# Layer-norm bias step and the two bf16 rounding copies of the query/key split moved from the vector to the scalar engine

A Trainium2 kernel in raw Bass, reviewed for correctness before it was run.

## The reference

~~~python
import numpy as np
import jax
import jax.numpy as jnp
def _softmax(x, axis=-1):
    return jax.nn.softmax(x, axis=axis)
def _gelu(x):
    return jax.nn.gelu(x, approximate=True)
def _silu(x):
    return jax.nn.silu(x)
def _sigmoid(x):
    return jax.nn.sigmoid(x)
def _layernorm(x, axis=-1, eps=1e-05):
    m = jnp.mean(x, axis=axis, keepdims=True)
    v = jnp.var(x, axis=axis, keepdims=True)
    return (x - m) / jnp.sqrt(v + eps)
def _scatter_add(tgt, idx, src, axis=0):
    return tgt.at[idx].add(src)
def _segment_sum(src, seg, n):
    return jax.ops.segment_sum(src, seg, n)
kernel_name = 'mk_adj_seq_d2_adj_r2_e0c559'
def setup_inputs(seed: int=0):
    np.random.seed(seed)
    _w = jnp.asarray
    def _rec_inputs():
        import jax
        import jax.numpy as jnp
        _gk = jax.random.key(seed)
        x = -0.0005207 + 1.001 * jax.random.normal(jax.random.fold_in(_gk, 1), (8, 1024, 128), jnp.float32)
        _w = (1.0 + jnp.arange(1024, dtype=jnp.float32)) ** (-0.5)
        _w = _w / _w.mean()
        _pij = jnp.clip(0.00195312 * _w[:, None] * _w[None, :], 0.0, 1.0)
        _a = jax.random.uniform(jax.random.fold_in(_gk, 2), (8, 1024, 1024)) < _pij
        adj = _a.astype(jnp.int32)
        return (x, adj)
    x, adj = _rec_inputs()
    def _L0_gnn_setup():
        import jax, jax.numpy as jnp
        import numpy as np
        ALPHA = 0.2
        NEG = -9000000000000000.0
        EPS = 1e-05
        def _gat(h, adj, W, a, out_features):
            Wh = jnp.matmul(h, W)
            Wh1 = jnp.matmul(Wh, a[:out_features])
            Wh2 = jnp.matmul(Wh, a[out_features:])
            e = Wh1 + jnp.swapaxes(Wh2, 1, 2)
            e = jax.nn.leaky_relu(e, negative_slope=ALPHA)
            scores = jnp.where(adj > 0, e, NEG)
            att = jax.nn.softmax(scores, axis=1)
            return jnp.matmul(att, Wh)
        def _layernorm(x, g, b):
            mu = jnp.mean(x, axis=-1, keepdims=True)
            var = jnp.var(x, axis=-1, keepdims=True)
            return (x - mu) * jax.lax.rsqrt(var + EPS) * g + b
        key = jax.random.key(seed)
        ks = jax.random.split(key, 8)
        B, N, F, H = (2, 2048, 128, 512)
        x = jax.random.normal(ks[0], (B, N, F), dtype=jnp.float32)
        adj = jax.random.randint(ks[1], (B, N, N), 0, 2, dtype=jnp.int32)
        def xavier(k, shape):
            fan_in, fan_out = (shape[0], shape[1])
            lim = np.sqrt(6.0 / (fan_in + fan_out))
            return jax.random.uniform(k, shape, jnp.float32, -lim, lim)
        return {'x': x, 'adj': adj, 'W1': xavier(ks[2], (F, F)), 'a1': xavier(ks[3], (2 * F, 1)), 'W2': xavier(ks[4], (F, F)), 'a2': xavier(ks[5], (2 * F, 1)), 'w_ff1': xavier(ks[6], (F, H)), 'b_ff1': jnp.zeros((H,), jnp.float32), 'w_ff2': xavier(ks[7], (H, F)), 'b_ff2': jnp.zeros((F,), jnp.float32), 'g_ln1': jnp.ones((F,), jnp.float32), 'b_ln1': jnp.zeros((F,), jnp.float32), 'g_ln2': jnp.ones((F,), jnp.float32), 'b_ln2': jnp.zeros((F,), jnp.float32)}
    _L0_gnn_all = _L0_gnn_setup()
    _L0_gnn_in = {k: v for k, v in _L0_gnn_all.items() if k in ('W1', 'a1', 'W2', 'a2', 'w_ff1', 'b_ff1', 'w_ff2', 'b_ff2', 'g_ln1', 'b_ln1', 'g_ln2', 'b_ln2')}
    del _L0_gnn_all
    def _L1_gnn_setup():
        import jax, jax.numpy as jnp
        import numpy as np
        B, N, D = (8, 512, 128)
        H = 8
        DH = D // H
        R = 4
        FF = 512
        EPS = 1e-05
        def _lin(k, fan_in, shape):
            return jax.random.normal(k, shape, jnp.float32) * (1.0 / np.sqrt(fan_in))
        def _ln(x, g, b):
            m = x.mean(-1, keepdims=True)
            v = ((x - m) ** 2).mean(-1, keepdims=True)
            return (x - m) * jax.lax.rsqrt(v + EPS) * g + b
        key = jax.random.key(seed)
        ks = jax.random.split(key, 16)
        src = jax.random.normal(ks[0], (B, N, D), jnp.float32)
        adj_matrix = jax.random.randint(ks[1], (B, N, N), 0, 5, dtype=jnp.int32)
        Wq = _lin(ks[2], D, (D, D))
        bq = jnp.zeros((D,), jnp.float32)
        Wk = _lin(ks[3], D, (D, D))
        bk = jnp.zeros((D,), jnp.float32)
        Wv = _lin(ks[4], D, (R, D, D))
        bv = jnp.zeros((R, D), jnp.float32)
        Wo = _lin(ks[5], D, (D, D))
        bo = jnp.zeros((D,), jnp.float32)
        W1 = _lin(ks[6], D, (D, FF))
        b1 = jnp.zeros((FF,), jnp.float32)
        W2 = _lin(ks[7], FF, (FF, D))
        b2 = jnp.zeros((D,), jnp.float32)
        g1 = jnp.ones((D,), jnp.float32)
        beta1 = jnp.zeros((D,), jnp.float32)
        g2 = jnp.ones((D,), jnp.float32)
        beta2 = jnp.zeros((D,), jnp.float32)
        return dict(src=src, adj_matrix=adj_matrix, Wq=Wq, bq=bq, Wk=Wk, bk=bk, Wv=Wv, bv=bv, Wo=Wo, bo=bo, W1=W1, b1=b1, W2=W2, b2=b2, g1=g1, beta1=beta1, g2=g2, beta2=beta2)
    _L1_gnn_all = _L1_gnn_setup()
    _L1_gnn_in = {k: v for k, v in _L1_gnn_all.items() if k in ('Wq', 'bq', 'Wk', 'bk', 'Wv', 'bv', 'Wo', 'bo', 'W1', 'b1', 'W2', 'b2', 'g1', 'beta1', 'g2', 'beta2')}
    del _L1_gnn_all
    return {'x': x, 'adj': adj, 'L0_gnn_W1': _L0_gnn_in['W1'], 'L0_gnn_a1': _L0_gnn_in['a1'], 'L0_gnn_W2': _L0_gnn_in['W2'], 'L0_gnn_a2': _L0_gnn_in['a2'], 'L0_gnn_w_ff1': _L0_gnn_in['w_ff1'], 'L0_gnn_b_ff1': _L0_gnn_in['b_ff1'], 'L0_gnn_w_ff2': _L0_gnn_in['w_ff2'], 'L0_gnn_b_ff2': _L0_gnn_in['b_ff2'], 'L0_gnn_g_ln1': _L0_gnn_in['g_ln1'], 'L0_gnn_b_ln1': _L0_gnn_in['b_ln1'], 'L0_gnn_g_ln2': _L0_gnn_in['g_ln2'], 'L0_gnn_b_ln2': _L0_gnn_in['b_ln2'], 'L1_gnn_Wq': _L1_gnn_in['Wq'], 'L1_gnn_bq': _L1_gnn_in['bq'], 'L1_gnn_Wk': _L1_gnn_in['Wk'], 'L1_gnn_bk': _L1_gnn_in['bk'], 'L1_gnn_Wv': _L1_gnn_in['Wv'], 'L1_gnn_bv': _L1_gnn_in['bv'], 'L1_gnn_Wo': _L1_gnn_in['Wo'], 'L1_gnn_bo': _L1_gnn_in['bo'], 'L1_gnn_W1': _L1_gnn_in['W1'], 'L1_gnn_b1': _L1_gnn_in['b1'], 'L1_gnn_W2': _L1_gnn_in['W2'], 'L1_gnn_b2': _L1_gnn_in['b2'], 'L1_gnn_g1': _L1_gnn_in['g1'], 'L1_gnn_beta1': _L1_gnn_in['beta1'], 'L1_gnn_g2': _L1_gnn_in['g2'], 'L1_gnn_beta2': _L1_gnn_in['beta2']}
def reference(x, adj, L0_gnn_W1, L0_gnn_a1, L0_gnn_W2, L0_gnn_a2, L0_gnn_w_ff1, L0_gnn_b_ff1, L0_gnn_w_ff2, L0_gnn_b_ff2, L0_gnn_g_ln1, L0_gnn_b_ln1, L0_gnn_g_ln2, L0_gnn_b_ln2, L1_gnn_Wq, L1_gnn_bq, L1_gnn_Wk, L1_gnn_bk, L1_gnn_Wv, L1_gnn_bv, L1_gnn_Wo, L1_gnn_bo, L1_gnn_W1, L1_gnn_b1, L1_gnn_W2, L1_gnn_b2, L1_gnn_g1, L1_gnn_beta1, L1_gnn_g2, L1_gnn_beta2):
    import jax
    import jax.numpy as jnp
    def _L0_gnn_ref(x, adj, W1, a1, W2, a2, w_ff1, b_ff1, w_ff2, b_ff2, g_ln1, b_ln1, g_ln2, b_ln2):
        import jax, jax.numpy as jnp
        import numpy as np
        ALPHA = 0.2
        NEG = -9000000000000000.0
        EPS = 1e-05
        def _gat(h, adj, W, a, out_features):
            Wh = jnp.matmul(h, W)
            Wh1 = jnp.matmul(Wh, a[:out_features])
            Wh2 = jnp.matmul(Wh, a[out_features:])
            e = Wh1 + jnp.swapaxes(Wh2, 1, 2)
            e = jax.nn.leaky_relu(e, negative_slope=ALPHA)
            scores = jnp.where(adj > 0, e, NEG)
            att = jax.nn.softmax(scores, axis=1)
            return jnp.matmul(att, Wh)
        def _layernorm(x, g, b):
            mu = jnp.mean(x, axis=-1, keepdims=True)
            var = jnp.var(x, axis=-1, keepdims=True)
            return (x - mu) * jax.lax.rsqrt(var + EPS) * g + b
        Fout = W1.shape[1]
        residual = x
        h = _gat(x, adj, W1, a1, Fout)
        h = _gat(h, adj, W2, a2, W2.shape[1])
        h = _layernorm(residual + h, g_ln1, b_ln1)
        residual2 = h
        ff = jnp.matmul(jax.nn.relu(jnp.matmul(h, w_ff1) + b_ff1), w_ff2) + b_ff2
        return _layernorm(residual2 + ff, g_ln2, b_ln2)
    def _L1_gnn_ref(src, adj_matrix, Wq, bq, Wk, bk, Wv, bv, Wo, bo, W1, b1, W2, b2, g1, beta1, g2, beta2):
        import jax, jax.numpy as jnp
        import numpy as np
        B, N, D = (8, 512, 128)
        H = 8
        DH = D // H
        R = 4
        FF = 512
        EPS = 1e-05
        def _lin(k, fan_in, shape):
            return jax.random.normal(k, shape, jnp.float32) * (1.0 / np.sqrt(fan_in))
        def _ln(x, g, b):
            m = x.mean(-1, keepdims=True)
            v = ((x - m) ** 2).mean(-1, keepdims=True)
            return (x - m) * jax.lax.rsqrt(v + EPS) * g + b
        Bb, Nn, Dm = src.shape
        h, dh = (H, Dm // H)
        q = (src @ Wq + bq).reshape(Bb, Nn, h, dh).transpose(0, 2, 1, 3)
        k = (src @ Wk + bk).reshape(Bb, Nn, h, dh).transpose(0, 2, 1, 3)
        scores = jnp.einsum('bhid,bhjd->bhij', q, k) / np.sqrt(dh)
        attn = jax.nn.softmax(scores, axis=-1)
        out = jnp.zeros_like(q)
        for r in range(Wv.shape[0]):
            v_r = (src @ Wv[r] + bv[r]).reshape(Bb, Nn, h, dh).transpose(0, 2, 1, 3)
            mask = (adj_matrix == r)[:, None]
            out = out + jnp.einsum('bhij,bhjd->bhid', attn * mask, v_r)
        attn_out = out.transpose(0, 2, 1, 3).reshape(Bb, Nn, Dm) @ Wo + bo
        x = _ln(src + attn_out, g1, beta1)
        ff = jax.nn.gelu(x @ W1 + b1, approximate=False) @ W2 + b2
        return _ln(x + ff, g2, beta2)
    x = _L0_gnn_ref(x, adj, L0_gnn_W1, L0_gnn_a1, L0_gnn_W2, L0_gnn_a2, L0_gnn_w_ff1, L0_gnn_b_ff1, L0_gnn_w_ff2, L0_gnn_b_ff2, L0_gnn_g_ln1, L0_gnn_b_ln1, L0_gnn_g_ln2, L0_gnn_b_ln2)
    x = _L1_gnn_ref(x, adj, L1_gnn_Wq, L1_gnn_bq, L1_gnn_Wk, L1_gnn_bk, L1_gnn_Wv, L1_gnn_bv, L1_gnn_Wo, L1_gnn_bo, L1_gnn_W1, L1_gnn_b1, L1_gnn_W2, L1_gnn_b2, L1_gnn_g1, L1_gnn_beta1, L1_gnn_g2, L1_gnn_beta2)
    return x
_drawn_inputs = setup_inputs
def setup_inputs(seed=0):
    import zlib
    import numpy as np
    out = dict(_drawn_inputs(seed))
    spreads = {'L0_gnn_b_ff1': (0.0, 0.1),
     'L0_gnn_b_ff2': (0.0, 0.1),
     'L0_gnn_g_ln1': (1.0, 0.2),
     'L0_gnn_b_ln1': (0.0, 0.1),
     'L0_gnn_g_ln2': (1.0, 0.2),
     'L0_gnn_b_ln2': (0.0, 0.1),
     'L1_gnn_bq': (0.0, 0.8),
     'L1_gnn_bk': (0.0, 0.8),
     'L1_gnn_bv': (0.0, 0.1),
     'L1_gnn_bo': (0.0, 0.1),
     'L1_gnn_b1': (0.0, 0.1),
     'L1_gnn_b2': (0.0, 0.1),
     'L1_gnn_g1': (1.0, 0.2),
     'L1_gnn_beta1': (0.0, 0.1),
     'L1_gnn_g2': (1.0, 0.2),
     'L1_gnn_beta2': (0.0, 0.1)}
    factors = {}
    for name, (base, spread) in spreads.items():
        noise = np.random.default_rng([zlib.crc32(name.encode()), seed]).standard_normal(out[name].shape)
        drawn = base * np.exp(spread * noise) if base else spread * noise
        out[name] = jnp.asarray(drawn.astype(out[name].dtype))
    for name, factor in factors.items():
        out[name] = (out[name] * factor).astype(out[name].dtype)
    return out
~~~

## The kernel before

This version passed the check below.

Parts that the change does not touch are left out, as marked.

~~~python
import concourse.bass as bass
from concourse import mybir
from contextlib import ExitStack
F32 = mybir.dt.float32
BF16 = mybir.dt.bfloat16
I32 = mybir.dt.int32
U8 = mybir.dt.uint8
ALU = mybir.AluOpType
ACT = mybir.ActivationFunctionType
AX = mybir.AxisListType
P = 128
B, N, F = 8, 1024, 128
HID = 512
NH, DH = 8, 16
VW = DH + 1
NT = N // P
HALF = 512
NHALF = N // HALF
HC = HID // P
EPS = 1e-5
FAR = 2.0 ** 100
QK_PIECES = [(0, 0), (0, 1), (1, 0), (1, 1), (0, 2), (2, 0)]
KROWS = 16 * len(QK_PIECES)
CROWS = 3
SROWS = KROWS + CROWS
STEPS = NT * NHALF * 2
COLS = {}
# ... lines 28 to 32 left out
NCOLS = sum(n for _, n in COLS.values())
def bank_plan():
    def ln(i):
        return [("xc", i, 0), ("xc", i, 1), ("var", i), ("bc", i, 0), ("bc", i, 1)]
    def ff(i):
# ... lines 38 to 55 left out
def build(nc, xT, adjT, gwt, mats, wv, wo, cols, bv, outT):
    nc.disable_value_cache = True
    ctx = ExitStack()
    with ctx:
        def sb(name, shape, dt=F32):
            return ctx.enter_context(nc.sbuf_tensor(name, shape, dt))
        def ps(name, shape, dt=F32):
            return ctx.enter_context(nc.psum_tensor(name, shape, dt))
        MAT = sb("MAT", [P, mats.shape[1]])
# ... lines 65 to 75 left out
        WV = sb("WV", [P, 2, P])
        WO = sb("WO", [P, 2, P])
        COL = sb("COL", [P, NCOLS])
        BQ4 = sb("BQ4", [P, 1])
        BVD = sb("BVD", [P, 2, P])
        WREP = sb("WREP", [P, 2, P])
        WX = sb("WX", [P, 2, P + 1])
        CEN = sb("CEN", [P, P])
        MEAN = sb("MEAN", [P, P])
        SEL = sb("SEL", [P, 4])
        IDF = sb("IDF", [P, P])
        POW = sb("POW", [P, NT])
        IDB = sb("IDB", [P, P], BF16)
        HALFN = sb("HALFN", [P, 1])
        WVX = sb("WVX", [P, 3, P])
        BVX = sb("BVX", [P, 3, P])
        def col(name, c=0):
            return COL[:, COLS[name][0] + c:COLS[name][0] + c + 1]
        QS = sb("QS", [P, NH, N], BF16)
        KS = sb("KS", [P, NH, N], BF16)
        VV = sb("VV", [P, NT * 2 * NH * VW + 32])
        V4 = VV[:, 0:NT * 2 * NH * VW].rearrange("p (t w h d) -> p t w h d", t=NT, w=2, h=NH)
        M1 = sb("M1", [P, NT, N], U8)
        MX = sb("MX", [P, 2, NT, 4])
        MNEG = sb("MNEG", [P, 2, NT, 4])
        MR = sb("MR", [P, 2, NT, 4])
        CM = sb("CM", [P, 2, NT, CROWS, 4], BF16)
        CR = sb("CR", [CROWS * 4, N], BF16)
        PT = sb("PT", [P, 3, 4, HALF])
        PM = sb("PM", [P, 2, 4, HALF])
        U = sb("U", [P, 4, HALF])
        RES = sb("RES", [P, N])
        FLAG = sb("FLAG", [P, 1], I32)
        VC = sb("VC", [P, 3, 4, 32])
        XB = PT[:, 2, 1, 0:P]
        AR = PT[:, 2, 0, :].bitcast(I32)
        MK, BELOW = PT[:, 1, 0:3, :], PT[:, 1, 3, :]
        GWT = PT[:, 1, 0, 0:2 * P].rearrange("p (k f) -> p k f", k=2)
        WVR = PT[:, 0, 0, :].rearrange("p (r f) -> p r f", r=4)
        BV = PT[:, 0, 1, :].rearrange("p (r f) -> p r f", r=4)
        AREP = PT[:, 0, 2, 0:2 * P].rearrange("p (k f) -> p k f", k=2)
        ZERO = PT[:, 0, 3, 0:P]
        XT = sb("XT", [P, N])
        AM = sb("AM", [P, N], I32)
        AN = sb("AN", [P, N], I32)
        NM = sb("NM", [P, NT, N], BF16)
        WH = sb("WH", [P, NT, P + 1])
        WHS = sb("WHS", [P, 4, P])
        LMIN = sb("LMIN", [P, NT])
        ESUM = sb("ESUM", [P, NT])
        ERCP = sb("ERCP", [P, NT])
        LP = [sb(f"LP{i}", [P, 2, HALF]) for i in range(5)]
        SN = sb("SN", [P, N])
# ... lines 129 to 131 left out
        QP = sb("QP", [P, 2, 3, N], BF16)
        RCP = sb("RCP", [P, 16, 4])
        CHK = sb("CHK", [P, NT])
        FMAX = sb("FMAX", [P, 1])
        AREAS = {}
# ... lines 137 to 146 left out
        QK = AREAS["pre"][0].rearrange("p (w a) n -> p w (a n)", w=2)
        OT = AREAS["post"][3]
        SEEN = PT[:, 0, 0, :].bitcast(BF16)
# ... lines 150 to 156 left out
        def sem(name, n=1):
            sems[name] = ctx.enter_context(nc.semaphore(name))
# ... lines 159 to 181 left out
        w_in = ctx.enter_context(nc.semaphore("w_in"))
        made = ctx.enter_context(nc.semaphore("made"))
        dmade = ctx.enter_context(nc.semaphore("dmade"))
        flag_seen = ctx.enter_context(nc.semaphore("flag_seen"))
        tile_there = ctx.enter_context(nc.semaphore("tile_there"))
        lp_seen = ctx.enter_context(nc.semaphore("lp_seen"))
        wo_zero = ctx.enter_context(nc.semaphore("wo_zero"))
        pmade = ctx.enter_context(nc.semaphore("pmade"))
        prep_full = ctx.enter_context(nc.semaphore("prep_full"))
        AHEAD = {"r_done"}
        def graph_of(g, shift):
            return g[0], g[1] + shift
        def is_graph(g, number):
            return isinstance(g[0], int) and g[0] + g[1] == number
        def is_first(g):
            return is_graph(g, 0)
        def at(name, b, n):
# ... lines 199 to 204 left out
        def bank_full(b, key):
            part, i, n = plan[key]
            return at(f"{part}_full{i}", b, n + 1)
        def bank_read(b, key):
            part, i, n = plan[key]
            return at(f"{part}_free{i}", b, n + 1)
# ... lines 211 to 214 left out
        def bank(key):
            part, i, _ = plan[key]
            return {"gat": ms[0:2], "pre": [ms[2], pv], "val": ms[0:2], "post": ms[0:2]}[part][i]
        def hs(half):
            return slice(half * HALF, (half + 1) * HALF)
        def at_step(name, step, n):
# ... lines 221 to 226 left out
        MAX_TICKS = NH * NT
        FLAG_TICK = 54
        M1_TICKS = [5, 10, 15, 21, 26, 34, 39, 44]
        NM_TICKS = [7, 12, 17, 23, 28, 36, 41, 50]
        ATT = 4 * NT
# ... lines 232 to 237 left out
        NW = 5 + NH
        block = ctx.enter_context(nc.Block())
        VAL, HEAD, LN, FF, GAT, QKV, SPLIT = NT // 2 + 1, 11, 9, 20, 9 + NT, 4, 8
# ... lines 241 to 263 left out
        def _(sp):
# ... lines 265 to 272 left out
            def load_x(b, first):
                if not first:
                    sp.wait_ge(*bank_read(graph_of(b, -1), ("gout", 1, 1)))
                sp.dma_start(XT[:, :], xT[b[0] + b[1]]).then_inc(sems["x_in"], 16)
            def load_am(b, t, first):
# ... lines 278 to 285 left out
            def stack(b, g):
                for piece, ready in ((0, "p1_ready"), (1, "p2_ready"), (2, "p3_ready")):
                    for w, dst in enumerate((QS, KS)):
                        sp.wait_ge(*at(ready, b, w + 1))
                        for slot, pair in enumerate(QK_PIECES):
                            if pair[w] == piece:
                                sp.dma_start(dst[slot * DH:(slot + 1) * DH, 4 * g:4 * g + 4, :],
                                             QP[64 * g:64 * g + 64, w, piece, :]).then_inc(sems[f"stack_in{g}"], 16)
            def negated_maxima(b, g):
                sp.wait_ge(*at("ct_read", b, g + 1))
# ... lines 296 to 300 left out
            def post(b, in_loop):
                yield from idle(HEAD + 2 * LN + FF)
                sp.wait_ge(*at("post_ln", b, 4))
                sp.dma_start(outT[b[0] + b[1]], OT).then_inc(sems["out_done"], 16)
            def pre(b, has_post):
                yield from idle(2 * LN + FF + QKV + SPLIT)
# ... lines 307 to 343 left out
        def _(pool):
# ... lines 345 to 360 left out
            def ln(b, i, part):
                yield from idle(4)
                pool.wait_ge(*bank_read(b, ("var", i)))
                FA, SQ, XC, YT, HT, VE, RS = AREAS[part]
                nc.gpsimd.tensor_tensor(RS, VE, POW[:, :], ALU.pow).then_inc(sems[part + "_rs"], 1)
# ... lines 366 to 380 left out
            def make_m1(b, t, has_post):
                if t == 0 and has_post:
                    pool.wait_ge(*at("u_done", b, 0))
                pool.wait_ge(*at("am_in", b, 16 * (t + 1)))
                pool.sem_inc(tile_there, 1)
                nc.gpsimd.tensor_scalar(M1[:, t, :], AM[:, :], 1.0, None, ALU.is_equal).then_inc(sems["m1_ready"], 1)
            def make_nm(b, t):
                if t == 0:
# ... lines 389 to 392 left out
            def main(b, has_post, has_pre, has_gat):
                side = layers_of((gat, pre, val, post), b, has_post, has_pre)
                for tick in range(MAX_TICKS):
                    if tick in M1_TICKS:
                        make_m1(b, M1_TICKS.index(tick), has_post)
                    if has_gat and tick in NM_TICKS:
                        make_nm(graph_of(b, 2), NM_TICKS.index(tick))
                    next(side, None)
                rest(side)
            rest(pre((0, 0), False))
# ... lines 403 to 409 left out
        def _(act):
            act.sem_inc(sems["r_done"], 1)
            act.wait_ge(w_in, 16 * NW)
            act.wait_ge(dmade, 15)
            nc.scalar.mul(BQ4[:, :], col("bq"), 0.25).then_inc(made, 1)
            act.wait_ge(made, 1)
            for k, name in enumerate(("a1s", "a2s")):
                act.wait_ge(pmade, 11)
                nc.scalar.activation(AREP[:, k, :], ZERO, ACT.Identity, bias=col(name)).then_inc(made, 1)
            for k in range(2):
                act.wait_ge(prep_full, k + 1)
                nc.scalar.mul(WREP[:, k, :], st[k][:, 0, 0:P], -1.0).then_inc(made, 1)
                nc.scalar.mul(WX[:, k, P:P + 1], st[k][:, 1, 0:1], -0.8).then_inc(made, 1)
                nc.scalar.copy(WX[:, k, 0:P], gW[k]).then_inc(made, 1)
            def ln(b, i, part):
                FA, SQ, XC, YT, HT, VE, RS = AREAS[part]
                yield
                for half in range(2):
                    key = ("xc", i, half)
                    act.wait_ge(*bank_full(b, key))
                    nc.scalar.copy(XC[:, half, :], bank(key)[:, :])
                    nc.scalar.activation(SQ[:, half, :], bank(key)[:, :], ACT.Square).then_inc(free(key), 1)
                    yield
                yield from idle(LN - 3)
            def ff(b, i, part, func, bias):
                FA = AREAS[part][0]
                for half in range(2):
                    yield
                    for c in range(HC):
                        key = ("f1", i, half, c)
                        act.wait_ge(*bank_full(b, key))
                        nc.scalar.activation(FA[:, c, :], bank(key)[:, :], func, bias=col(bias, c)).then_inc(free(key), 1)
                        yield from idle(2)
                    yield
            def keep_input(b, before):
                if before is not None:
                    act.wait_ge(*bank_read(before, ("wo", 1)))
                act.wait_ge(*at("pre_ln", b, 4))
                nc.scalar.copy(RES[:, :], X2[:, :]).then_inc(sems["res_ready"], 1)
            def val(b, has_post, has_pre):
                if not has_post:
                    keep_input(b, None)
                yield from idle(VAL)
            def post(b, in_loop):
                yield from idle(2)
                act.wait_ge(*bank_read(b, ("sm",)))
                act.wait_ge(*at("u_done", b, 2))
                FA = AREAS["post"][0]
                for gi in range(4):
                    nc.scalar.copy(FA[:, gi, :].rearrange("p (a k) -> p a k", k=32),
                                   RCP[:, 4 * gi:4 * gi + 4, :].rearrange("p a (h o) -> p (a h) o", o=1)
                                   .to_broadcast([P, 16, 32])).then_inc(sems["rx_ready"], 1)
                    yield
                yield from idle(HEAD - 6)
                if in_loop:
                    keep_input(graph_of(b, 1), b)
                yield from ln(b, 2, "post")
                yield from ff(b, 1, "post", ACT.Gelu, "b1")
                yield from ln(b, 3, "post")
            def seen(b, t, has_post):
                act.wait_ge(*at("am_in", b, 16 * (t + 1)))
                if t == 0 and has_post:
                    act.wait_ge(*at("u_done", b, 0))
                if t >= 1 or has_post:
                    act.wait_ge(*at("am_seen", b, t))
                nc.scalar.activation(SEEN, AM[:, :], ACT.Square, bias=HALFN[:, :],
                                     accum_out=CHK[:, t:t + 1]).then_inc(sems["am_seen"], 1)
            def gat(b):
                for k in range(2):
                    yield
                    for half in range(2):
                        key = ("s", k, half)
                        act.wait_ge(*bank_full(b, key))
                        nc.scalar.mul(SN2[:, hs(half)], bank(key)[:, :], 0.2).then_inc(sems["sn_ready"], 1)
                        nc.scalar.copy(SN[:, hs(half)], bank(key)[:, :]).then_inc(free(key), 1)
                        yield
                    for w in range(3):
                        key = ("wh", k, w)
                        act.wait_ge(*bank_full(b, key))
                        n = min(3, NT - 3 * w)
                        nc.scalar.copy(WH[:, 3 * w:3 * w + n, :],
                                       bank(key)[:, 0:n * (P + 1)].rearrange("p (t f) -> p t f", t=n)).then_inc(free(key), 1)
                        if w < 2:
                            yield
                    for j in range(NT + 3):
                        t = j - 1
                        if 0 <= t < NT:
                            act.wait_ge(*at("lm_ready", b, NT * k + t + 1))
                            e = LP[t % 5][:, :, :].rearrange("p a n -> p (a n)")
                            nc.scalar.activation(e, e, ACT.Exp, scale=-1.0, bias=LMIN[:, t:t + 1],
                                                 accum_out=ESUM[:, t:t + 1]).then_inc(sems["e_ready"], 1)
                        yield
                    if k == 0:
                        for half in range(2):
                            key = ("gout", 0, half)
                            act.wait_ge(*bank_full(b, key))
                            nc.scalar.copy(H1[:, hs(half)], bank(key)[:, :]).then_inc(free(key), 1)
                    yield
            def pre(b, has_post):
                if not is_graph(b, 0) and not is_graph(b, 1):
                    act.wait_ge(*at("u_done", graph_of(b, -1), 0))
                yield from ln(b, 0, "pre")
                yield from ff(b, 0, "pre", ACT.Relu, "bff1")
                yield from ln(b, 1, "pre")
                for w, half in ((0, 0), (0, 1), (1, 0), (1, 1)):
                    if half == 0:
                        yield
                    key = ("qk"[w], half)
                    act.wait_ge(*bank_full(b, key))
                    nc.scalar.activation(QK[:, w, hs(half)], bank(key)[:, :], ACT.Identity,
                                         bias=BQ4[:, :] if w == 0 else col("bk"),
                                         scale=0.25 if w == 0 else 1.0).then_inc(free(key), 1)
                    if half == 1:
                        yield
                yield from idle(SPLIT)
            def maxima_out(b, g):
                act.wait_ge(*at("ct_full", b, g + 1))
                if g == 1:
                    act.wait_ge(*at("c_in", b, 16 * CROWS))
                elif not is_first(b):
                    act.wait_ge(*at("c_in", b, 0))
                ct = (st[1][:, 0, :], pv[:, :])[g]
                nc.scalar.copy(CR[:, :], ct.bitcast(BF16)[0:CROWS * 4, :]).then_inc(sems["ct_read"], 1)
            def output_out(b, n, has_post):
                act.wait_ge(*at("p_used", b, n))
                gi = n // NT - 1
                if gi == 0 and has_post:
                    act.wait_ge(*bank_full(graph_of(b, -1), ("wo", 1)))
                nc.scalar.copy(U[:, gi, :], pv[:, :]).then_inc(sems["u_ready"], 1)
            def general_step(b, t, it, g, step):
                act.wait_ge(*at_step("r_done", step, 0))
                act.dma_start(AR, adj_t[b[0] + b[1], t, :, it, :]).then_inc(sems["r_adj"], 16)
                nc.scalar.copy(XB, RES[:, :].rearrange("p (t n) -> p t n", t=NT)[:, t, :]).then_inc(sems["r_xb"], 1)
                act.wait_ge(*at_step("r_st", step, 1))
                for pr in range(2):
                    ins = nc.scalar.activation(PT[:, 0, 2 * pr:2 * pr + 2, :], st[pr][:, :, :], ACT.Exp)
                ins.then_inc(sems["r_p"], 1)
            def main(b, has_post, has_pre, has_gat):
                side = layers_of((gat, pre, val, post), b, has_post, has_pre)
                for tick in range(MAX_TICKS):
                    if tick in M1_TICKS:
                        seen(b, M1_TICKS.index(tick), has_post)
                    if tick == MAX_TICKS // 2 + 2:
                        maxima_out(b, 0)
                    next(side, None)
                rest(side)
                act.wait_ge(*at("am_seen", b, NT))
                if has_pre:
                    act.wait_ge(*at("p3_ready", graph_of(b, 1), 2))
                side = gat_of((gat, pre, val, post), b, has_gat)
                for n in range(ATT):
                    g = n // (2 * NT)
                    if n % (2 * NT) == 0 and (g == 1 or not is_first(b)):
                        act.wait_ge(*at("u_done", b, g))
                    for pr in range(2):
# ... lines 565 to 597 left out
        def _(dve):
# ... lines 599 to 602 left out
            nc.vector.memset(HALFN[:, :], -0.5).then_inc(dmade, 1)
            dve.wait_ge(dmade, 4)
            nc.vector.memset(V4[:, :, 0, :, DH:DH + 1], 1.0).then_inc(dmade, 1)
            dve.wait_ge(w_in, 16 * NW)
            nc.vector.tensor_copy(WV[:, 0, :], WVR[:, 0, :]).then_inc(dmade, 1)
            nc.vector.tensor_copy(BVD[:, 0, :], BV[:, 0, :]).then_inc(dmade, 1)
            nc.vector.tensor_tensor(WV[:, 1, :], WVR[:, 1, :], WVR[:, 0, :], ALU.subtract).then_inc(dmade, 1)
            nc.vector.tensor_tensor(BVD[:, 1, :], BV[:, 1, :], BV[:, 0, :], ALU.subtract).then_inc(dmade, 1)
            for dst, src in ((WVX, WVR), (BVX, BV)):
                for r in range(2):
                    nc.vector.tensor_tensor(dst[:, r, :], src[:, 2 + r, :], src[:, 0, :], ALU.subtract).then_inc(dmade, 1)
                nc.vector.tensor_scalar(dst[:, 2, :], src[:, 0, :], -1.0, None, ALU.mult).then_inc(dmade, 1)
            def ln(b, i, part, g, be, dst=None):
                FA, SQ, XC, YT, HT, VE, RS = AREAS[part]
                dst = HT if dst is None else dst
                yield from idle(4)
                key = ("var", i)
                dve.wait_ge(*bank_full(b, key))
                nc.vector.tensor_scalar(VE, bank(key)[:, 0:NT], EPS, None, ALU.add).then_inc(free(key), 1)
                yield from idle(2)
                for half in range(2):
                    key = ("bc", i, half)
                    dve.wait_ge(*bank_full(b, key))
                    nc.vector.scalar_tensor_tensor(out=XC[:, half, :], in0=XC[:, half, :], scalar=col(g),
                                                   in1=bank(key)[:, :], op0=ALU.mult, op1=ALU.mult).then_inc(free(key), 1)
                    yield
                for half in range(2):
                    dve.wait_ge(*bank_read(b, ("bc", i, half)))
                    if i == 1 and half == 0 and not is_first(b):
                        dve.wait_ge(*at("res_ready", b, 0))
                    nc.vector.tensor_scalar(dst[:, hs(half)], XC[:, half, :], col(be), None, ALU.add).then_inc(
                        sems[part + "_ln"], 1)
                yield
            def ff_out(b, i, part, bias):
                FA, SQ, XC, YT, HT, VE, RS = AREAS[part]
                for half in range(2):
                    yield from idle(FF // 2 - 1)
                    key = ("f2", i, half)
                    dve.wait_ge(*bank_full(b, key))
                    nc.vector.scalar_tensor_tensor(out=YT[:, hs(half)], in0=bank(key)[:, :], scalar=col(bias),
                                                   in1=HT[:, hs(half)], op0=ALU.add, op1=ALU.add).then_inc(free(key), 1)
                    yield
            def val(b, has_post, has_pre):
                if has_post:
                    dve.wait_ge(*at("p_used", b, 0))
                else:
                    dve.wait_ge(dmade, 15)
                yield
                for i in range(NT // 2):
                    key = ("v", i)
                    dve.wait_ge(*bank_full(b, key))
                    for j in range(2):
                        ins = nc.vector.tensor_tensor(
                            V4[:, 2 * i + j, :, :, 0:DH].rearrange("p w h d -> p (w h) d"),
                            bank(key)[:, 256 * j:256 * (j + 1)].rearrange("p (g d) -> p g d", d=DH),
                            BVD[:, :, :].rearrange("p w (h d) -> p (w h) d", d=DH), ALU.add)
                    ins.then_inc(free(key), 1)
                    yield
            def post(b, in_loop):
# ... lines 662 to 670 left out
                    yield
                yield
                for half in range(2):
                    key = ("wo", half)
                    dve.wait_ge(*bank_full(b, key))
                    if half == 0:
                        dve.wait_ge(*at("res_ready", b, 1))
                        if not in_loop:
                            dve.wait_ge(*at("out_done", b, 0))
                    nc.vector.scalar_tensor_tensor(out=OT[:, hs(half)], in0=bank(key)[:, :], scalar=col("bo"),
                                                   in1=RES[:, hs(half)], op0=ALU.add, op1=ALU.add).then_inc(free(key), 1)
                    yield
                yield from ln(b, 2, "post", "g1", "be1")
                yield from ff_out(b, 1, "post", "b2")
                yield from ln(b, 3, "post", "g2", "be2", OT)
            def make_nm(b, t):
                dve.wait_ge(*at("an_in", b, 16 * (t + 1)))
                nc.vector.tensor_scalar(NM[:, t, :], AN[:, :], 0.0, FAR, ALU.is_le, ALU.mult).then_inc(sems["nm_ready"], 1)
            def logits(b, k, t):
                if t == 0:
                    for half in range(2):
                        dve.wait_ge(*bank_read(b, ("s", k, half)))
                if t % 3 == 0:
                    dve.wait_ge(*bank_read(b, ("wh", k, t // 3)))
                if t >= 5:
                    dve.wait_ge(*at("e_used", b, (NT - 1) * k + t - 4))
                nc.vector.scalar_tensor_tensor(out=LP[t % 5][:, :, :].rearrange("p a n -> p (a n)"), in0=SN[:, :],
                                               scalar=WH[:, t, P:P + 1], in1=SN2[:, :], op0=ALU.add, op1=ALU.min).then_inc(sems["lp_ready"], 1)
            def masked(b, k, t):
                if k == 0:
# ... lines 701 to 704 left out
                nc.vector.tensor_tensor_reduce(out=lp, in0=lp, in1=NM[:, t, :],
                                               scale=1.0, scalar=3e38, op0=ALU.add, op1=ALU.min,
                                               accum_out=LMIN[:, t:t + 1]).then_inc(sems["lm_ready"], 1)
            def norm(b, k, t):
# ... lines 709 to 711 left out
                if t >= 4:
                    dve.wait_ge(*at("e_used", b, (NT - 1) * k + t - 3))
                nc.vector.tensor_scalar(WHS[:, t % 4, :], WH[:, t, 0:P], ERCP[:, t:t + 1], None, ALU.mult).then_inc(
                    sems["whs_ready"], 1)
            def gat(b):
                here = isinstance(b[0], int) and b[0] + b[1] < 2
                for k in range(2):
                    yield from idle(4)
                    if k == 0 and here:
                        if not is_first(b):
                            dve.wait_ge(*at("lm_ready", b, 0))
                        make_nm(b, 0)
                    yield
                    logits(b, k, 0)
                    for j in range(NT + 3):
                        if k == 0 and here and j + 1 < NT:
                            make_nm(b, j + 1)
                        if j + 1 < NT:
# ... lines 730 to 732 left out
                        if 0 <= j - 2 < NT:
                            norm(b, k, j - 2)
                        yield
                    if k == 1:
                        for half in range(2):
                            key = ("gout", 1, half)
                            dve.wait_ge(*bank_full(b, key))
                            if half == 0:
                                dve.wait_ge(*at("x_in", b, 16))
                            nc.vector.tensor_tensor(H1[:, hs(half)], bank(key)[:, :], XT[:, hs(half)], ALU.add).then_inc(free(key), 1)
                    yield
            def pre(b, has_post):
                yield from ln(b, 0, "pre", "gln1", "bln1")
                yield from ff_out(b, 0, "pre", "bff2")
                yield from ln(b, 1, "pre", "gln2", "bln2", X2)
                yield from idle(QKV)
                for w in range(2):
                    for half in range(2):
                        dve.wait_ge(*bank_read(b, ("qk"[w], half)))
                    if w == 0 and not is_first(b):
                        dve.wait_ge(*at("stack_in0", b, 0))
                        dve.wait_ge(*at("stack_in1", b, 0))
                    nc.vector.tensor_copy(QP[:, w, 0, :], QK[:, w, :]).then_inc(sems["p1_ready"], 1)
                    yield
                for w in range(2):
                    dve.wait_ge(*at("p1_ready", b, w + 1))
                    nc.vector.tensor_tensor(QK[:, w, :], QK[:, w, :], QP[:, w, 0, :], ALU.subtract).then_inc(sems["r1_ready"], 1)
                    yield
                for w in range(2):
                    dve.wait_ge(*at("r1_ready", b, w + 1))
                    nc.vector.tensor_copy(QP[:, w, 1, :], QK[:, w, :]).then_inc(sems["p2_ready"], 1)
                    yield
                for w in range(2):
                    dve.wait_ge(*at("p2_ready", b, w + 1))
                    nc.vector.tensor_tensor(QP[:, w, 2, :], QK[:, w, :], QP[:, w, 1, :], ALU.subtract).then_inc(sems["p3_ready"], 1)
                    yield
            def pieces_of_maxima(b, g):
                dve.wait_ge(*at("mx_read", b, 4 * NT * (g + 1)))
                nc.vector.tensor_scalar(MNEG[:, g], MX[:, g], -1.0, None, ALU.mult).then_inc(sems["mneg_ready"], 1)
                dve.wait_ge(*at("mneg_ready", b, g + 1))
                nc.vector.tensor_copy(CM[:, g, :, 0, :], MNEG[:, g]).then_inc(sems["c1_ready"], 1)
                dve.wait_ge(*at("c1_ready", b, g + 1))
                nc.vector.tensor_tensor(MR[:, g], MNEG[:, g], CM[:, g, :, 0, :], ALU.subtract).then_inc(sems["mr_ready"], 1)
                dve.wait_ge(*at("mr_ready", b, g + 1))
                nc.vector.tensor_copy(CM[:, g, :, 1, :], MR[:, g]).then_inc(sems["c2_ready"], 1)
                dve.wait_ge(*at("c2_ready", b, g + 1))
                nc.vector.tensor_tensor(CM[:, g, :, 2, :], MR[:, g], CM[:, g, :, 1, :], ALU.subtract).then_inc(sems["cm_ready"], 1)
            def general_step(t, it, g, step):
                dve.wait_ge(*at_step("r_done", step, 0))
# ... lines 782 to 784 left out
                for r in range(3):
                    ins = nc.vector.tensor_tensor(VC[:, r, :, 0:DH], vx[:, r, g, :].rearrange("p (h d) -> p h d", d=DH),
                                                  bx[:, r, g, :].rearrange("p (h d) -> p h d", d=DH), ALU.add)
                ins.then_inc(sems["r_vc"], 1)
                dve.wait_ge(*at_step("r_adj", step, 16))
                nc.vector.tensor_scalar(BELOW, AR, 0.0, None, ALU.is_lt).then_inc(sems["r_below"], 1)
                nc.vector.tensor_scalar(MK[:, 0, :], AR, 2.0, None, ALU.is_equal)
                nc.vector.tensor_scalar(MK[:, 1, :], AR, 3.0, None, ALU.is_equal)
                dve.wait_ge(*at_step("r_below", step, 1))
                nc.vector.scalar_tensor_tensor(out=MK[:, 2, :], in0=AR, scalar=3.0, in1=BELOW,
                                               op0=ALU.is_gt, op1=ALU.add).then_inc(sems["r_mask"], 1)
                dve.wait_ge(*at_step("r_mask", step, 1))
                dve.wait_ge(*at_step("r_p", step, 1))
# ... lines 798 to 803 left out
                u = U[:, :, :].rearrange("p (g i) n -> p g i n", g=2)[:, g, it, :]
                nc.vector.tensor_tensor(u, u, pv[:, :], ALU.add).then_inc(sems["r_done"], 1)
            def general_flag(b):
                dve.wait_ge(*at("fl_full", b, 1))
                nc.vector.reduce_max(FMAX[:, :], st[(FLAG_TICK + 1) % 2][:, 0, 0:NT], AX.X).then_inc(sems["fl_read"], 1)
                dve.wait_ge(*at("fl_read", b, 1))
                nc.vector.tensor_scalar(FLAG[:, :], FMAX[:, :], N / 4.0, None, ALU.is_gt).then_inc(sems["flag_ready"], 1)
            def main(b, has_post, has_pre, has_gat):
                side = layers_of((gat, pre, val, post), b, has_post, has_pre)
# ... lines 813 to 828 left out
                if has_pre:
                    dve.wait_ge(*at("p3_ready", graph_of(b, 1), 2))
                dve.wait_ge(*at("m1_ready", b, NT))
                side = gat_of((gat, pre, val, post), b, has_gat)
                for n in range(ATT):
                    g, it, t = n // (NHALF * NT), n // NT % NHALF, n % NT
                    for pr in range(2):
# ... lines 836 to 838 left out
                        nc.vector.tensor_tensor(
                            PM[:, n % 2, 2 * pr:2 * pr + 2, :], PT[:, n % 3, 2 * pr:2 * pr + 2, :],
                            M1[:, t:t + 1, hs(it)].to_broadcast([P, 2, HALF]), ALU.mult).then_inc(sems["pm_ready"], 1)
                    first_step(side, n)
                    if n % (2 * NT) == 2 * NT - 1:
# ... lines 844 to 867 left out
        def _(pe):
# ... lines 869 to 871 left out
            for k in range(2):
                pe.wait_ge(made, 3)
                nc.tensor.matmul(st[k][:, 0, 0:P], GWT[:, k, :], AREP[:, k, :], start=True, stop=True)
                nc.tensor.matmul(st[k][:, 1, 0:1], GWT[:, k, :], col(("a1t", "a2t")[k]), start=True, stop=True).then_inc(prep_full, 1)
            pe.wait_ge(made, 9)
            def part_begins(b, part):
                for i in range(len(used[part])):
                    pe.wait_ge(*at(f"{part}_free{i}", b, used[part][i]))
            def ln(b, i, part, made_by, src=None):
                FA, SQ, XC, YT, HT, VE, RS = AREAS[part]
                src = YT if src is None else src
                for half in range(2):
                    key = ("xc", i, half)
                    pe.wait_ge(*bank_read(b, made_by(half)))
                    if not first_use(key):
                        pe.wait_ge(*bank_idle(b, key))
                    nc.tensor.matmul(bank(key)[:, :], CEN[:, :], src[:, hs(half)], start=True, stop=True).then_inc(full(key), 1)
                    yield
                yield
                pe.wait_ge(*bank_read(b, ("xc", i, 0)))
                pe.wait_ge(*bank_read(b, ("xc", i, 1)))
                key = ("var", i)
                pe.wait_ge(*bank_idle(b, key))
# ... lines 895 to 910 left out
            def ff(b, i, part, w1, w2):
                FA, SQ, XC, YT, HT, VE, RS = AREAS[part]
# ... lines 913 to 917 left out
                def down(half, c):
                    key = ("f2", i, half)
                    pe.wait_ge(*bank_read(b, ("f1", i, half, c)))
                    if c == 0:
                        pe.wait_ge(*bank_idle(b, key))
# ... lines 923 to 925 left out
                for half in range(2):
                    pe.wait_ge(*at(part + "_ln", b, 2))
                    up(half, 0)
                    yield from idle(2)
# ... lines 930 to 951 left out
            def post(b, in_loop):
# ... lines 953 to 973 left out
                for gi in range(4):
                    pe.wait_ge(*bank_read(b, ("rb", gi)))
                for half in range(2):
                    key = ("wo", half)
# ... lines 978 to 986 left out
            def gat(b):
# ... lines 988 to 991 left out
                for k in range(2):
# ... lines 993 to 995 left out
                    else:
                        for half in range(2):
                            pe.wait_ge(*bank_read(b, ("gout", 0, half)))
                    for half in range(2):
                        key = ("s", k, half)
                        if not first_use(key):
                            pe.wait_ge(*bank_idle(b, key))
                        nc.tensor.matmul(bank(key)[:, :], WREP[:, k, :], h[:, hs(half)], start=True, stop=True).then_inc(full(key), 1)
                    yield
                    yield
# ... lines 1006 to 1030 left out
            def pre(b, has_post):
# ... lines 1032 to 1037 left out
                for w, half in ((0, 0), (0, 1), (1, 0), (1, 1)):
                    key = ("qk"[w], half)
                    pe.wait_ge(*bank_idle(b, key))
                    nc.tensor.matmul(bank(key)[:, :], (Wq, Wk)[w], X2[:, hs(half)], start=True, stop=True).then_inc(full(key), 1)
                    if half == 1:
                        yield from idle(2)
# ... lines 1044 to 1171 left out
def kernel(**inputs):
# ... lines 1173 to 1202 left out
    for name, v in arrays.items():
        v = np.ascontiguousarray(v)
        given["in_" + name] = v
        args.append(nc.dram_tensor("in_" + name, v.shape, mybir.dt.from_np(v.dtype), kind="ExternalInput").ap())
    args.append(nc.dram_tensor("out_T", (B, F, N), F32, kind="ExternalOutput").ap())
# ... lines 1208 to 1211 left out
~~~

## The change

The vector engine carries the mask multiplies, the maxima and most of the layer side work, so part of that work moves to the scalar engine. The closing bias add of every layer norm becomes an Identity activation with a per-partition bias. The first and second bf16 roundings of QK become scalar copies, while the vector engine keeps the two subtractions. Idle counts are adjusted so that each step stays on its old tick, and the waits move with the instructions.

~~~diff
--- before.py
+++ after.py
@@ -420,18 +420,26 @@
                 act.wait_ge(prep_full, k + 1)
                 nc.scalar.mul(WREP[:, k, :], st[k][:, 0, 0:P], -1.0).then_inc(made, 1)
                 nc.scalar.mul(WX[:, k, P:P + 1], st[k][:, 1, 0:1], -0.8).then_inc(made, 1)
                 nc.scalar.copy(WX[:, k, 0:P], gW[k]).then_inc(made, 1)
-            def ln(b, i, part):
+            def ln(b, i, part, be, dst=None):
                 FA, SQ, XC, YT, HT, VE, RS = AREAS[part]
+                dst = HT if dst is None else dst
                 yield
                 for half in range(2):
                     key = ("xc", i, half)
                     act.wait_ge(*bank_full(b, key))
                     nc.scalar.copy(XC[:, half, :], bank(key)[:, :])
                     nc.scalar.activation(SQ[:, half, :], bank(key)[:, :], ACT.Square).then_inc(free(key), 1)
                     yield
-                yield from idle(LN - 3)
+                yield from idle(LN - 4)
+                for half in range(2):
+                    act.wait_ge(*bank_read(b, ("bc", i, half)))
+                    if i == 1 and half == 0 and not is_first(b):
+                        act.wait_ge(*at("res_ready", b, 0))
+                    nc.scalar.activation(dst[:, hs(half)], XC[:, half, :], ACT.Identity, bias=col(be)).then_inc(
+                        sems[part + "_ln"], 1)
+                yield
             def ff(b, i, part, func, bias):
                 FA = AREAS[part][0]
                 for half in range(2):
                     yield
@@ -462,11 +470,11 @@
                     yield
                 yield from idle(HEAD - 6)
                 if in_loop:
                     keep_input(graph_of(b, 1), b)
-                yield from ln(b, 2, "post")
+                yield from ln(b, 2, "post", "be1")
                 yield from ff(b, 1, "post", ACT.Gelu, "b1")
-                yield from ln(b, 3, "post")
+                yield from ln(b, 3, "post", "be2", OT)
             def seen(b, t, has_post):
                 act.wait_ge(*at("am_in", b, 16 * (t + 1)))
                 if t == 0 and has_post:
                     act.wait_ge(*at("u_done", b, 0))
@@ -507,11 +515,11 @@
                     yield
             def pre(b, has_post):
                 if not is_graph(b, 0) and not is_graph(b, 1):
                     act.wait_ge(*at("u_done", graph_of(b, -1), 0))
-                yield from ln(b, 0, "pre")
+                yield from ln(b, 0, "pre", "bln1")
                 yield from ff(b, 0, "pre", ACT.Relu, "bff1")
-                yield from ln(b, 1, "pre")
+                yield from ln(b, 1, "pre", "bln2", X2)
                 for w, half in ((0, 0), (0, 1), (1, 0), (1, 1)):
                     if half == 0:
                         yield
                     key = ("qk"[w], half)
@@ -520,9 +528,22 @@
                                          bias=BQ4[:, :] if w == 0 else col("bk"),
                                          scale=0.25 if w == 0 else 1.0).then_inc(free(key), 1)
                     if half == 1:
                         yield
-                yield from idle(SPLIT)
+                for w in range(2):
+                    for half in range(2):
+                        act.wait_ge(*bank_read(b, ("qk"[w], half)))
+                    if w == 0 and not is_first(b):
+                        act.wait_ge(*at("stack_in0", b, 0))
+                        act.wait_ge(*at("stack_in1", b, 0))
+                    nc.scalar.copy(QP[:, w, 0, :], QK[:, w, :]).then_inc(sems["p1_ready"], 1)
+                    yield
+                yield from idle(2)
+                for w in range(2):
+                    act.wait_ge(*at("r1_ready", b, w + 1))
+                    nc.scalar.copy(QP[:, w, 1, :], QK[:, w, :]).then_inc(sems["p2_ready"], 1)
+                    yield
+                yield from idle(2)
             def maxima_out(b, g):
                 act.wait_ge(*at("ct_full", b, g + 1))
                 if g == 1:
                     act.wait_ge(*at("c_in", b, 16 * CROWS))
@@ -611,11 +632,10 @@
             for dst, src in ((WVX, WVR), (BVX, BV)):
                 for r in range(2):
                     nc.vector.tensor_tensor(dst[:, r, :], src[:, 2 + r, :], src[:, 0, :], ALU.subtract).then_inc(dmade, 1)
                 nc.vector.tensor_scalar(dst[:, 2, :], src[:, 0, :], -1.0, None, ALU.mult).then_inc(dmade, 1)
-            def ln(b, i, part, g, be, dst=None):
+            def ln(b, i, part, g):
                 FA, SQ, XC, YT, HT, VE, RS = AREAS[part]
-                dst = HT if dst is None else dst
                 yield from idle(4)
                 key = ("var", i)
                 dve.wait_ge(*bank_full(b, key))
                 nc.vector.tensor_scalar(VE, bank(key)[:, 0:NT], EPS, None, ALU.add).then_inc(free(key), 1)
@@ -625,14 +645,8 @@
                     dve.wait_ge(*bank_full(b, key))
                     nc.vector.scalar_tensor_tensor(out=XC[:, half, :], in0=XC[:, half, :], scalar=col(g),
                                                    in1=bank(key)[:, :], op0=ALU.mult, op1=ALU.mult).then_inc(free(key), 1)
                     yield
-                for half in range(2):
-                    dve.wait_ge(*bank_read(b, ("bc", i, half)))
-                    if i == 1 and half == 0 and not is_first(b):
-                        dve.wait_ge(*at("res_ready", b, 0))
-                    nc.vector.tensor_scalar(dst[:, hs(half)], XC[:, half, :], col(be), None, ALU.add).then_inc(
-                        sems[part + "_ln"], 1)
                 yield
             def ff_out(b, i, part, bias):
                 FA, SQ, XC, YT, HT, VE, RS = AREAS[part]
                 for half in range(2):
@@ -679,11 +693,11 @@
                             dve.wait_ge(*at("out_done", b, 0))
                     nc.vector.scalar_tensor_tensor(out=OT[:, hs(half)], in0=bank(key)[:, :], scalar=col("bo"),
                                                    in1=RES[:, hs(half)], op0=ALU.add, op1=ALU.add).then_inc(free(key), 1)
                     yield
-                yield from ln(b, 2, "post", "g1", "be1")
+                yield from ln(b, 2, "post", "g1")
                 yield from ff_out(b, 1, "post", "b2")
-                yield from ln(b, 3, "post", "g2", "be2", OT)
+                yield from ln(b, 3, "post", "g2")
             def make_nm(b, t):
                 dve.wait_ge(*at("an_in", b, 16 * (t + 1)))
                 nc.vector.tensor_scalar(NM[:, t, :], AN[:, :], 0.0, FAR, ALU.is_le, ALU.mult).then_inc(sems["nm_ready"], 1)
             def logits(b, k, t):
@@ -741,32 +755,23 @@
                                 dve.wait_ge(*at("x_in", b, 16))
                             nc.vector.tensor_tensor(H1[:, hs(half)], bank(key)[:, :], XT[:, hs(half)], ALU.add).then_inc(free(key), 1)
                     yield
             def pre(b, has_post):
-                yield from ln(b, 0, "pre", "gln1", "bln1")
+                yield from ln(b, 0, "pre", "gln1")
                 yield from ff_out(b, 0, "pre", "bff2")
-                yield from ln(b, 1, "pre", "gln2", "bln2", X2)
+                yield from ln(b, 1, "pre", "gln2")
                 yield from idle(QKV)
-                for w in range(2):
-                    for half in range(2):
-                        dve.wait_ge(*bank_read(b, ("qk"[w], half)))
-                    if w == 0 and not is_first(b):
-                        dve.wait_ge(*at("stack_in0", b, 0))
-                        dve.wait_ge(*at("stack_in1", b, 0))
-                    nc.vector.tensor_copy(QP[:, w, 0, :], QK[:, w, :]).then_inc(sems["p1_ready"], 1)
-                    yield
-                for w in range(2):
-                    dve.wait_ge(*at("p1_ready", b, w + 1))
-                    nc.vector.tensor_tensor(QK[:, w, :], QK[:, w, :], QP[:, w, 0, :], ALU.subtract).then_inc(sems["r1_ready"], 1)
-                    yield
-                for w in range(2):
-                    dve.wait_ge(*at("r1_ready", b, w + 1))
-                    nc.vector.tensor_copy(QP[:, w, 1, :], QK[:, w, :]).then_inc(sems["p2_ready"], 1)
-                    yield
-                for w in range(2):
-                    dve.wait_ge(*at("p2_ready", b, w + 1))
-                    nc.vector.tensor_tensor(QP[:, w, 2, :], QK[:, w, :], QP[:, w, 1, :], ALU.subtract).then_inc(sems["p3_ready"], 1)
-                    yield
+                for piece, rounded in ((0, "p1_ready"), (1, "p2_ready")):
+                    yield from idle(2)
+                    for w in range(2):
+                        dve.wait_ge(*at(rounded, b, w + 1))
+                        if piece == 0:
+                            nc.vector.tensor_tensor(QK[:, w, :], QK[:, w, :], QP[:, w, 0, :], ALU.subtract).then_inc(
+                                sems["r1_ready"], 1)
+                        else:
+                            nc.vector.tensor_tensor(QP[:, w, 2, :], QK[:, w, :], QP[:, w, 1, :], ALU.subtract).then_inc(
+                                sems["p3_ready"], 1)
+                        yield
             def pieces_of_maxima(b, g):
                 dve.wait_ge(*at("mx_read", b, 4 * NT * (g + 1)))
                 nc.vector.tensor_scalar(MNEG[:, g], MX[:, g], -1.0, None, ALU.mult).then_inc(sems["mneg_ready"], 1)
                 dve.wait_ge(*at("mneg_ready", b, g + 1))
~~~

## The check

The check is the build for the chip, then a run in the instruction-level simulator with its race detector on. The run must end, and the outputs must be finite and agree with the reference within bounds. The ways it can end:

A. it passes
B. a data race: two accesses to the same memory (SBUF, PSUM or DRAM) that nothing orders, a PSUM bank conflict among them
C. a semaphore race: a wait that different increments can meet, or an increment or clear that is not ordered with a wait and can change what the wait sees
D. deadlock or hang: instructions wait on each other for ever, whether the build finds the cycle, the simulator stops, or the run times out
E. NaN or inf turns up in an output or on the way
F. wrong values: finite, but they differ from the reference by more than the check allows
G. a read of memory that was never written or still holds another tile's data, or an access out of bounds
H. the build refuses the kernel: no space, an operand or instruction that the hardware rules do not allow, or a check of the builder such as low-precision accumulation
I. the chip stops the program with an error

## The review, before the run

**Tick counts.**
- The scalar `ln` yields 1 + 2 + `idle(LN - 4)` = 5 + 1 = 9 = LN. Its bias step is on tick 8.
- The vector `ln` yields 4 + 2 + 2 + 1 = 9, with the `bc` multiplies on ticks 6 and 7. The bias therefore follows them by one tick, where it was before.
- In the split, the scalar side yields 2 + 2 + 2 + 2 = 8 = SPLIT. The vector side yields `idle(2)` + 2, twice, also 8.
- Counting from the start of the split, p1 is on 0 and 1, r1 on 2 and 3, p2 on 4 and 5, and p3 on 6 and 7. Every wait points to an earlier tick, so no cycle appears.

**XC.**
- The vector engine multiplies it in place and increments the `bc` free count. The scalar engine waits `bank_read(b, ("bc", i, half))` before reading that half.
- The next scalar copy under the name XC follows `bank_full` of a later `xc`. Inside one part that is downstream of `_ln`, through PE's `pe.wait_ge(*at(part + "_ln", b, 2))`.

**HT.**
- The scalar engine now writes it. PE waits `_ln` ≥ 2 before the up matmuls.
- `ff_out` reads HT on the vector engine after `bank_full` of `f2`, which lies downstream of that PE wait.
- The next write of HT waits on a `bc` free count, which the vector engine gives after its `ff_out` read.

**X2.**
- Its readers are the PE q/k and v matmuls and `keep_input`.
- The `res_ready` wait moved along. `keep_input` for the current graph sits at scalar tick 0, or at 5 + 2 + 4 + 5 = 16 if `val` and `post` run in turn beside `pre`. The overwrite is at `pre` tick 37, so the self-wait is already met.
- PE's v matmuls precede the later `xc` and `bc` matmuls that the scalar engine depends on.

**OT.**
- It is YT of the post area. PE has read YT before `xc` is full, and the scalar engine waits on that before it reaches the bias.
- The output DMA waits `post_ln` ≥ 4: two halves in each of two norms, still four increments. Any later writer that respects `out_done` is also after the scalar write.

**QK and QP.**
- The scalar engine waits for its own q/k increments before p1. Before w = 0 it also waits `stack_in0` and `stack_in1` of earlier graphs, so QP is not overwritten under the DMAs.
- r1 waits `p1_ready`, p2 waits `r1_ready`, and p3 waits `p2_ready`. Each semaphore still gets two increments per graph.
- The vector write of `QP[:, w, 2, :]` inherits the `stack_in` wait through `p1_ready`.
- The stacks that the scalar engine waits for belong to the graph now being scored and need nothing from a later scalar tick.

**Semaphores with several writers.** The `_free` counts take increments from both engines, but each use of a bank waits for the previous release. The new scalar waits therefore see an ordered count.

**Least trusted place: the end of norm 3 in `post`.** The last reader of XC is now the scalar engine, and the vector engine no longer waits for its own `bc` multiply. The AREAS definitions are not shown and may alias PT, PM or LP. Among the later writers seen are these:
- `logits` writes LP only after `bank_read(b, ("s", k, half))`, which the scalar engine gives in its attention loop, after its layer work.
- PM takes PT as input, so it needs scalar exponentials from that same loop.
- The exponentials into PT and the copies into U are written by the scalar engine itself. For `pre`, its `p3_ready` wait is downstream of its own XC reads.

Both of these vector paths pass through a scalar increment later than the bias step. That covers the scalar read and the earlier vector multiply.

**Numerics.** Identity with scale 1 and an fp32 bias is the same sum. A copy to bf16 is the same rounding, and each remainder is taken from the stored piece, so the split stays self-consistent.

**Legality.** Every operand involved is in SBUF, the bias is a [P, 1] fp32 column as for `bk`, and shapes are unchanged. All four `ln` calls on each of the two engines match the new signatures.

Chances: A 85%, B 7%, C 2%, D 3%, E 0.5%, F 1%, G 0.5%, H 0.5%, I 0.5%.

Forecast: A

## The result

The version passed the check.

## Why

The run shows no race, no hang and no value out of bounds. The account below of why is read from the code; no run with a wait left out is shown.

**The multiply before the bias.** The vector engine multiplies XC in place and increments the free count of `bc`. The scalar engine then reads the same half on another engine. The moved line `act.wait_ge(*bank_read(b, ("bc", i, half)))` orders the two for each half. Without it, the bias could read XC before the multiply.

**The readers of HT.** The vector engine's `ff_out` reads HT with no wait of its own on the bias. The chain holds through PE: `pe.wait_ge(*at(part + "_ln", b, 2))` stands before the up matmuls, these lead to `f1` and `f2`, and `ff_out` waits for `bank_full` of `f2`. Two halves per norm still give two increments, and `post_ln` still reaches 4 before the output DMA. A dropped or doubled increment would starve these waits or pass them early.

**X2 and waits of an engine on itself.** Three of the scalar engine's waits on its own increments are new. The q/k release before p1 follows that engine's own activations. The other two are these.
- `keep_input` waits `pre_ln` ≥ 4 for the graph being scored. The scalar engine issued those four bias steps in the pass before, or before the main loop for the first graph.
- The bias of norm 1 waits `res_ready` for earlier graphs. `keep_input` stands at tick 0, or at 5 + 2 + 4 + 5 = 16 if `val` and `post` run in turn. The bias is at 9 + 20 + 8 = 37 if `pre` starts at tick 0.

If the bias came before `keep_input` in scalar order, the engine would wait on its own later instruction for ever. `layers_of` is left out, so the start ticks are assumed; the run having ended shows that no such wait hung, not which ticks were used.

**The split.** Scalar and vector alternate on one buffer: p1, r1, p2, p3. Each step waits for the step before with `b, w + 1`, and each semaphore still has one incrementing engine. The vector remainder overwrites QK only after `p1_ready`, and the second rounding reads it only after `r1_ready`. The ticks are 0–1, 2–3, 4–5 and 6–7, and both sides yield 8, which is SPLIT. If the scalar side had kept `idle(SPLIT)` as well, it would have yielded 16 ticks and moved any later scalar work of that side schedule off its tick.

**Reuse of QK and QP.** The `stack_in0` and `stack_in1` waits moved with the first writer of QP, and the vector write of piece 2 inherits them through `p1_ready`. QK is the FA area, which the scalar engine writes again for the next graph. The last vector read is p3, and `act.wait_ge(*at("p3_ready", graph_of(b, 1), 2))` stands before the attention loop of the pass that prepares the graph, so before the next graph's writes. That wait does not name graph 0, which is prepared before the main loop.

**Numerics.** Identity with an fp32 column bias replaces an fp32 add. Each remainder is taken from the bf16 piece actually stored, so the three pieces still sum back to the value to the same order.

**Not settled.** The AREAS definitions, `layers_of` and much of the SP and PE code are left out, so any aliasing of XC beyond the LP, PM, PT and U cases in the review is covered only by the passing run. Whether the change saves time is not shown.

## On a chip

Not run on a chip. The ScalarE page, "ScalarE: Activation LUTs", lists identity at a 1-ULP generation budget and puts copy and identity in every table set, so neither a large error nor an extra table load is expected; nothing shown settles how the chip rounds the scalar bf16 copies. The time is open too: the page says VectorE is up to about 3× faster per element for simple arithmetic in bf16, so any gain depends on how loaded the two engines are.

## The review in hindsight

The forecast was right. The deciding step was to follow each moved instruction's readers and writers on the new engine: XC through the `bc` free count, HT through PE and `f2`, and the p1–r1–p2–p3 chain with its counts.

Placing `keep_input` at tick 0 or 16 and the overwrite at 37 addressed the suspicion of a scalar engine waiting on itself. It does assume how `layers_of` interleaves the parts, which the review gave only as an "if".

Three points were left thin. The QK bullet does not say what protects QK from the next graph's scalar writes while the vector engine still reads it for p3; the `p3_ready` wait before the attention loop answers that for a graph prepared in the main loop. The review also does not name one of the new self-waits, `pre_ln` inside `keep_input`. The claim that the stacks "need nothing from a later scalar tick" is given without a line. None of these changes the outcome.

## What to carry to other kernels

When an instruction moves to another engine, list every earlier access that same-engine order or a same-engine wait used to cover, and find the semaphore that now covers it across engines. Look also for waits that have become waits of an engine on itself, and show that the increment comes earlier in that engine's own order. Where engines step through a side schedule by ticks, count the yields on each side and check that every wait points to an earlier tick or otherwise closes no cycle.
